# Whole-layer kernel in raw Bass: graph attention over a masked adjacency, then a routed top-2 mixture-of-experts FFN with hand-written semaphores

A Trainium2 kernel in raw Bass, reviewed for correctness before it was run.

## The reference

~~~python
import numpy as np
import jax
import jax.numpy as jnp
def _softmax(x, axis=-1):
    return jax.nn.softmax(x, axis=axis)
def _gelu(x):
    return jax.nn.gelu(x, approximate=True)
def _silu(x):
    return jax.nn.silu(x)
def _sigmoid(x):
    return jax.nn.sigmoid(x)
def _layernorm(x, axis=-1, eps=1e-05):
    m = jnp.mean(x, axis=axis, keepdims=True)
    v = jnp.var(x, axis=axis, keepdims=True)
    return (x - m) / jnp.sqrt(v + eps)
def _scatter_add(tgt, idx, src, axis=0):
    return tgt.at[idx].add(src)
def _segment_sum(src, seg, n):
    return jax.ops.segment_sum(src, seg, n)
kernel_name = 'mk_adj_ffn_d1_adj_r2_d3022d'
def setup_inputs(seed: int=0):
    np.random.seed(seed)
    _w = jnp.asarray
    def _rec_inputs():
        import jax
        import jax.numpy as jnp
        _gk = jax.random.key(seed)
        x = -0.0005207 + 1.001 * jax.random.normal(jax.random.fold_in(_gk, 1), (2048, 128), jnp.float32)
        _w = (1.0 + jnp.arange(2048, dtype=jnp.float32)) ** (-0.5)
        _w = _w / _w.mean()
        _pij = jnp.clip(0.00195312 * _w[:, None] * _w[None, :], 0.0, 1.0)
        _a = jax.random.uniform(jax.random.fold_in(_gk, 2), (2048, 2048)) < _pij
        adj = _a.astype(jnp.int32)
        return (x, adj)
    x, adj = _rec_inputs()
    def _L0_gnn_setup():
        import jax, jax.numpy as jnp
        import numpy as np
        N = 4096
        D_IN = 128
        D_OUT = 128
        NEG_INF = -9000000000000000.0
        key = jax.random.key(seed)
        k1, k2, k3, k4 = jax.random.split(key, 4)
        node_features = jax.random.normal(k1, (N, D_IN), dtype=jnp.float32)
        adjacency_matrix = jax.random.randint(k2, (N, N), 0, 2, dtype=jnp.int32)
        W = jax.random.normal(k3, (D_OUT, D_IN), dtype=jnp.float32) / np.sqrt(D_IN)
        b_W = jnp.zeros((D_OUT,), dtype=jnp.float32)
        a_vec = jax.random.normal(k4, (2 * D_OUT,), dtype=jnp.float32) / np.sqrt(2 * D_OUT)
        b_a = jnp.zeros((1,), dtype=jnp.float32)
        return {'node_features': node_features, 'adjacency_matrix': adjacency_matrix, 'W': W, 'b_W': b_W, 'a_vec': a_vec, 'b_a': b_a}
    _L0_gnn_all = _L0_gnn_setup()
    _L0_gnn_in = {k: v for k, v in _L0_gnn_all.items() if k in ('W', 'b_W', 'a_vec', 'b_a')}
    del _L0_gnn_all
    def _L0_ffn_setup():
        import jax, jax.numpy as jnp
        import numpy as np
        D_IN, D_HID, D_OUT = (128, 256, 128)
        N_EXPERTS, TOP_K = (64, 2)
        B, S = (8, 2048)
        key = jax.random.key(seed)
        ks = jax.random.split(key, 8)
        scale_in = 1.0 / np.sqrt(D_IN)
        scale_hid = 1.0 / np.sqrt(D_HID)
        return {'x': jax.random.normal(ks[0], (B, S, D_IN), dtype=jnp.float32), 'Wr': jax.random.uniform(ks[1], (D_IN, N_EXPERTS), jnp.float32, -scale_in, scale_in), 'br': jax.random.uniform(ks[2], (N_EXPERTS,), jnp.float32, -scale_in, scale_in), 'W1': jax.random.uniform(ks[3], (N_EXPERTS, D_IN, D_HID), jnp.float32, -scale_in, scale_in), 'b1': jax.random.uniform(ks[4], (N_EXPERTS, D_HID), jnp.float32, -scale_in, scale_in), 'W2': jax.random.uniform(ks[5], (N_EXPERTS, D_HID, D_OUT), jnp.float32, -scale_hid, scale_hid), 'b2': jax.random.uniform(ks[6], (N_EXPERTS, D_OUT), jnp.float32, -scale_hid, scale_hid)}
    _L0_ffn_all = _L0_ffn_setup()
    _L0_ffn_in = {k: v for k, v in _L0_ffn_all.items() if k in ('Wr', 'br', 'W1', 'b1', 'W2', 'b2')}
    del _L0_ffn_all
    return {'x': x, 'adj': adj, 'L0_gnn_W': _L0_gnn_in['W'], 'L0_gnn_b_W': _L0_gnn_in['b_W'], 'L0_gnn_a_vec': _L0_gnn_in['a_vec'], 'L0_gnn_b_a': _L0_gnn_in['b_a'], 'L0_ffn_Wr': _L0_ffn_in['Wr'], 'L0_ffn_br': _L0_ffn_in['br'], 'L0_ffn_W1': _L0_ffn_in['W1'], 'L0_ffn_b1': _L0_ffn_in['b1'], 'L0_ffn_W2': _L0_ffn_in['W2'], 'L0_ffn_b2': _L0_ffn_in['b2']}
def reference(x, adj, L0_gnn_W, L0_gnn_b_W, L0_gnn_a_vec, L0_gnn_b_a, L0_ffn_Wr, L0_ffn_br, L0_ffn_W1, L0_ffn_b1, L0_ffn_W2, L0_ffn_b2):
    import jax
    import jax.numpy as jnp
    def _L0_gnn_ref(node_features, adjacency_matrix, W, b_W, a_vec, b_a):
        import jax, jax.numpy as jnp
        import numpy as np
        N = 4096
        D_IN = 128
        D_OUT = 128
        NEG_INF = -9000000000000000.0
        h = node_features @ W.T + b_W
        a1, a2 = (a_vec[:D_OUT], a_vec[D_OUT:])
        e = (h @ a1)[:, None] + (h @ a2)[None, :] + b_a[0]
        e = jnp.where(e > 0, e, 0.2 * e)
        scores = jnp.where(adjacency_matrix > 0, e, jnp.float32(NEG_INF))
        attention = jax.nn.softmax(scores, axis=1)
        h_prime = attention @ h
        return h_prime
    def _L0_ffn_ref(x, Wr, br, W1, b1, W2, b2):
        import jax, jax.numpy as jnp
        import numpy as np
        D_IN, D_HID, D_OUT = (128, 256, 128)
        N_EXPERTS, TOP_K = (64, 2)
        B, S = (8, 2048)
        Bx, Sx, D = x.shape
        xf = x.reshape(-1, D)
        T = xf.shape[0]
        E = Wr.shape[1]
        logits = xf @ Wr + br
        topk_logits, topk_idx = jax.lax.top_k(logits, TOP_K)
        gates = jax.nn.softmax(topk_logits, axis=1)
        combine = jnp.zeros((T, E), xf.dtype).at[jnp.arange(T)[:, None], topk_idx].add(gates)
        out = jnp.zeros((T, W2.shape[-1]), xf.dtype)
        for e in range(E):
            h = jax.nn.relu(xf @ W1[e] + b1[e])
            y = h @ W2[e] + b2[e]
            out = out + combine[:, e:e + 1] * y
        return out.reshape(Bx, Sx, -1)
    x = x + _L0_gnn_ref(_layernorm(x, axis=-1), adj, L0_gnn_W, L0_gnn_b_W, L0_gnn_a_vec, L0_gnn_b_a)
    x = x + _L0_ffn_ref(_layernorm(x, axis=-1)[None], L0_ffn_Wr, L0_ffn_br, L0_ffn_W1, L0_ffn_b1, L0_ffn_W2, L0_ffn_b2)[0]
    return x
_drawn_inputs = setup_inputs
def setup_inputs(seed=0):
    import zlib
    import numpy as np
    out = dict(_drawn_inputs(seed))
    spreads = {'L0_gnn_b_W': (0.0, 0.1)}
    factors = {'L0_ffn_b1': 4.594}
    for name, (base, spread) in spreads.items():
        noise = np.random.default_rng([zlib.crc32(name.encode()), seed]).standard_normal(out[name].shape)
        drawn = base * np.exp(spread * noise) if base else spread * noise
        out[name] = jnp.asarray(drawn.astype(out[name].dtype))
    for name, factor in factors.items():
        out[name] = (out[name] * factor).astype(out[name].dtype)
    return out
~~~

## The kernel

A first version; none has passed the check yet.

The kernel runs both layers in one program. Attention is software-pipelined over 16 row tiles, with a shifted leaky-ReLU softmax that also covers rows without neighbours. Each token is then routed to its two experts: ranks are counted with matmuls, rows are scattered into a DRAM table grouped by expert, and 96 tiles of 128 rows stream through a three-stage PE loop. Results are scattered back by token id and added to the residual, and retired attention buffers are reused to stay within SBUF.

~~~python
from contextlib import ExitStack
import concourse.bass as bass
from concourse import mybir
def build(nc, x, adj, w, w_t, b_w, a_vec, b_a, wr, br, w1b, w2, b2, out):
    F32, BF16, I32, U32 = mybir.dt.float32, mybir.dt.bfloat16, mybir.dt.int32, mybir.dt.uint32
    ALU, ACT = mybir.AluOpType, mybir.ActivationFunctionType
    AX = mybir.AxisListType
    P = 128
    N, D = x.shape
    T = N // P
    E = wr.shape[1]
    HID = w2.shape[2] * P
    HB = HID // P
    TOPK = 2
    GRP = 4
    NG = T // GRP
    CB = 4
    W1W = HID + HB
    ROW = D + 2
    ID_COL, GATE_COL = D, D + 1
    MAX_TILES = TOPK * N // P + E - 1
    U = 4
    TILES = -(-MAX_TILES // U) * U
    assert TILES <= P
    EPS = 1e-5
    SLOPE = 0.2
    PENALTY = -(2.0 ** 53)
    SKIP = 1 << 20
    LOWEST = -3.0e38
    ctx = ExitStack()
    with ctx:
        def sb(name, shape, dt=F32):
            return ctx.enter_context(nc.sbuf_tensor(name, shape, dt))
        def sem(name):
            return ctx.enter_context(nc.semaphore(name))
        table = nc.dram_tensor("table", (E * N, ROW), F32, kind="Internal").ap()
        result = nc.dram_tensor("result", (TOPK * N, D), F32, kind="Internal").ap()
        adj_r = sb("adj_r", [P, 4, N], I32)
        z_r = sb("z_r", [P, 3, N])
        pen = sb("pen", [P, N], BF16)
        pt_r = sb("pt_r", [P, 2, T, P])
        trow = sb("trow", [P, N])
        h = sb("h", [P, T, D + 2])
        s8 = sb("s8", [P, T])
        xs = sb("xs", [P, T, D])
        w2s = sb("w2s", [P, E, HB, D])
        store_row = sb("store_row", [P, U], I32)
        rows_out = sb("rows_out", [P, NG, GRP, TOPK, ROW])
        x2T = sb("x2T", [P, GRP * P])
        ident = sb("ident", [P, P])
        before = sb("before", [P, P], BF16)
        upto = sb("upto", [P, P], BF16)
        ones = sb("ones", [P, P], BF16)
        iota_e = sb("iota_e", [P, E])
        iota_i = sb("iota_i", [P, E], I32)
        pidx_i = sb("pidx_i", [P, 1], I32)
        pidx = sb("pidx", [P, 1])
        ids = sb("ids", [P, T, TOPK], I32)
        expo = sb("expo", [P, T])
        w_s = sb("w_s", [P, D])
        wt_s = sb("wt_s", [P, D + 1])
        a_s = sb("a_s", [P, 2])
        a_sum = sb("a_sum", [P, 1])
        a2rep = sb("a2rep", [P, P])
        bwrep = sb("bwrep", [P, P])
        a2w = sb("a2w", [P, P])
        bw_c = sb("bw_c", [P, 1])
        hbias = sb("hbias", [P, D + 1])
        ba_s = sb("ba_s", [P, 1])
        wr_s = sb("wr_s", [P, E])
        br_s = sb("br_s", [P, E])
        b2_s = sb("b2_s", [E, D])
        st = sb("st", [P, T, 6])
        mv = sb("mv", [P, T, 2])
        ve = sb("ve", [P, T])
        rstd = sb("rstd", [P, T])
        st2 = sb("st2", [P, T, 6])
        mv2 = sb("mv2", [P, T, 2])
        ve2 = sb("ve2", [P, T])
        rstd2 = sb("rstd2", [P, T])
        tmax = sb("tmax", [P, T])
        r8 = sb("r8", [P, T])
        v2 = sb("v2", [P, T])
        c_lo = sb("c_lo", [P, T])
        c_hi = sb("c_hi", [P, T])
        rinv = sb("rinv", [P, T])
        lg = sb("lg", [P, GRP, E])
        top8 = sb("top8", [P, GRP, 8])
        idx8 = sb("idx8", [P, GRP, 8], U32)
        idxf = sb("idxf", [P, GRP, TOPK])
        hot = sb("hot", [P, TOPK, GRP, E])
        both = sb("both", [P, T, E], BF16)
        cnt = sb("cnt", [P, NG + 1, E], BF16)
        cnt_t = sb("cnt_t", [P, 2, E], BF16)
        rk = sb("rk", [P, TOPK, GRP, E])
        rank = sb("rank", [P, TOPK, GRP])
        posf = sb("posf", [P, TOPK, GRP])
        pos = sb("pos", [P, NG, TOPK, GRP], I32)
        gd = sb("gd", [P, GRP])
        ge = sb("ge", [P, GRP])
        gs = sb("gs", [P, GRP])
        gate = sb("gate", [P, TOPK, GRP])
        cm = sb("cm", [P, TOPK, GRP, E])
        comb = sb("comb", [P, T, E])
        crow = sb("crow", [P, E])
        ci = sb("ci", [E, 1], I32)
        ci2 = sb("ci2", [E, 1], I32)
        ntf = sb("ntf", [E, 1])
        ntrep = sb("ntrep", [E, P], BF16)
        erow = sb("erow", [P, E])
        strow = sb("strow", [P, E])
        tg = sb("tg", [P, E])
        t_e = sb("t_e", [P, 1])
        t_hot = sb("t_hot", [P, E])
        t_junk = sb("t_junk", [P, 2, E])
        t_c = sb("t_c", [P, 1])
        t_s = sb("t_s", [P, 1])
        t_k = sb("t_k", [P, 1])
        t_last = sb("t_last", [P, 1])
        t_start = sb("t_start", [P, 1])
        t_ec = sb("t_ec", [P, 1])
        t_vals = sb("t_vals", [P, 3])
        z_flat = z_r[:, :, :].rearrange("p s n -> p (s n)")
        ends = [0]
        def carve(width):
            ends.append(ends[-1] + U * width)
            return z_flat[:, ends[-2]:ends[-1]].rearrange("p (u w) -> p u w", u=U)
        w1s = carve(W1W)
        rows_in = carve(ROW)
        xgT = carve(P)
        hT = carve(HB * P).rearrange("p u (b i) -> p u b i", b=HB)
        ys = carve(D)
        rest = z_flat[:, ends[-1]:ends[-1] + 6 * P].rearrange("p (k i) -> p k i", k=6)
        t_rep, etab, skip = rest[:, 0:3, :], rest[:, 3:5, :].bitcast(I32), rest[:, 5, :]
        xh = z_r[:, 0, :].rearrange("p (t d) -> p t d", t=T)
        xhT = z_r[:, 1, :]
        fill = z_r[:, 2, 0:ROW]
        combT = adj_r[0:E, 2, :].bitcast(F32)
        zl = adj_r[:, 0:2, :].bitcast(F32).rearrange("p k (t d) -> p k t d", t=T)
        bank = [ctx.enter_context(nc.psum_tensor(f"bank{i}", [P, 512], F32)) for i in range(8)]
        OB, M0, M1 = bank[4:6], bank[6], bank[7]
        d_x = [sem(f"d_x{i}") for i in range(4)]
        d_small = sem("d_small")
        d_br = sem("d_br")
        d_w2 = sem("d_w2")
        d_adj = [sem(f"d_adj{i}") for i in range(4)]
        d_fill = sem("d_fill")
        d_put = sem("d_put")
        s_const = sem("s_const")
        s_pool = sem("s_pool")
        s_fill = sem("s_fill")
        s_prep = sem("s_prep")
        s_stat = sem("s_stat")
        s_rstd = sem("s_rstd")
        s_norm = sem("s_norm")
        s_xT = sem("s_xT")
        s_xTs = sem("s_xTs")
        s_wa = sem("s_wa")
        s_was = sem("s_was")
        s_tr = sem("s_tr")
        s_trs = sem("s_trs")
        s_h = sem("s_h")
        s_hs = sem("s_hs")
        s_pen = sem("s_pen")
        s_z = sem("s_z")
        s_s8 = sem("s_s8")
        s_rv = sem("s_rv")
        s_lo = sem("s_lo")
        s_hi = sem("s_hi")
        s_low = sem("s_low")
        s_lk = sem("s_lk")
        s_pt = sem("s_pt")
        s_ea = sem("s_ea")
        s_o = sem("s_o")
        s_ri = sem("s_ri")
        s_x1 = sem("s_x1")
        s_st2 = sem("s_st2")
        s_mv2 = sem("s_mv2")
        s_ve2 = sem("s_ve2")
        s_rstd2 = sem("s_rstd2")
        s_row = sem("s_row")
        s_x2t = sem("s_x2t")
        s_x2s = sem("s_x2s")
        s_lgp = sem("s_lgp")
        s_lg = sem("s_lg")
        s_dve = sem("s_dve")
        s_gd = sem("s_gd")
        s_ge = sem("s_ge")
        s_gate = sem("s_gate")
        s_hot = sem("s_hot")
        s_both = sem("s_both")
        s_cnt = sem("s_cnt")
        s_rk = sem("s_rk")
        s_pos = sem("s_pos")
        s_comb = sem("s_comb")
        s_pl = sem("s_pl")
        s_ct = sem("s_ct")
        s_cts = sem("s_cts")
        s_b2 = sem("s_b2")
        s_base = sem("s_base")
        s_tp = sem("s_tp")
        s_tt = sem("s_tt")
        s_tab = sem("s_tab")
        e_w = [sem(f"e_w{i}") for i in range(U)]
        e_r = [sem(f"e_r{i}") for i in range(U)]
        e_put = [sem(f"e_put{i}") for i in range(U)]
        e_xt = sem("e_xt")
        e_xts = sem("e_xts")
        e_h = sem("e_h")
        e_ha = sem("e_ha")
        e_hb = sem("e_hb")
        e_y = sem("e_y")
        e_ys = sem("e_ys")
        e_id = sem("e_id")
        d_z = [sem(f"d_z{i}") for i in range(4)]
        s_f1 = sem("s_f1")
        s_f2 = sem("s_f2")
        d_out = sem("d_out")
        SMALL = 9 * 16
        block = ctx.enter_context(nc.Block())
        def xp(u):
            return bank[u % 2][:, 0:P]
        def hp(u, b):
            return bank[2 + 2 * b + u % 2][:, 0:P]
        def yp(u):
            return bank[6 + u % 2][:, 0:D]
        def low(t):
            return adj_r[:, t % 4, :].bitcast(F32)
        @block.sync
        def _(sp):
            xt = x.rearrange("(t p) d -> p t d", p=P)
            sp.dma_start(xs[:, 0:4, :], xt[:, 0:4, :]).then_inc(d_x[0], 16)
            sp.dma_start(adj_r[:, 0, :], adj[0:P, :]).then_inc(d_adj[0], 16)
            for c in range(1, 4):
                sp.dma_start(xs[:, 4 * c:4 * c + 4, :], xt[:, 4 * c:4 * c + 4, :]).then_inc(d_x[c], 16)
            for t in range(1, T):
                if t >= 4:
                    sp.wait_ge(s_lk, t - 3)
                sp.dma_start(adj_r[:, t % 4, :], adj[t * P:(t + 1) * P, :]).then_inc(d_adj[t % 4], 16)
                if t == 4:
                    sp.wait_ge(s_fill, 3)
                    sp.dma_start(table.rearrange("(e n) w -> n e w", e=E)[0:P, :, :],
                                 fill.rearrange("p (e w) -> p e w", e=1).to_broadcast([P, E, ROW])
                                 ).then_inc(d_fill, 16)
            sp.dma_start(w2s[:, :, :, :], w2).then_inc(d_w2, 16)
            sp.wait_ge(s_tab, 3)
            for u in range(U):
                if u == 0:
                    sp.wait_ge(d_put, 16 * TOPK * T)
                e = sp.value_load(etab[0:1, 0, u:u + 1], min_val=0, max_val=E - 1)
                r = sp.value_load(etab[0:1, 1, u:u + 1], min_val=0, max_val=E * N - P)
                sp.dma_start(rows_in[:, u, :], table[bass.ds(r, P), :]).then_inc(e_r[u], 16)
                sp.dma_start(w1s[:, u, :], w1b[bass.ds(e, 1), :, :].rearrange("e p w -> p (e w)")).then_inc(e_w[u], 16)
            with sp.Fori(1, TILES // U) as i:
                for u in range(U):
                    e = sp.value_load(etab[0:1, 0, bass.ds(i * U + u, 1)], min_val=0, max_val=E - 1)
                    r = sp.value_load(etab[0:1, 1, bass.ds(i * U + u, 1)], min_val=0, max_val=E * N - P)
                    sp.wait_ge(e_put[u], i * 16)
                    sp.dma_start(rows_in[:, u, :], table[bass.ds(r, P), :]).then_inc(e_r[u], 16)
                    sp.dma_start(w1s[:, u, :], w1b[bass.ds(e, 1), :, :].rearrange("e p w -> p (e w)")).then_inc(e_w[u], 16)
            for u in range(U):
                sp.wait_ge(e_put[u], 16 * (TILES // U))
            zt = result.rearrange("(k t p) d -> p k t d", k=TOPK, p=P)
            for c in range(4):
                for k in range(TOPK):
                    sp.dma_start(zl[:, k, 4 * c:4 * c + 4, :], zt[:, k, 4 * c:4 * c + 4, :]).then_inc(d_z[c], 16)
            ot = out.rearrange("(t p) d -> p t d", p=P)
            for c in range(4):
                sp.wait_ge(s_f2, c + 1)
                sp.dma_start(ot[:, 4 * c:4 * c + 4, :], xs[:, 4 * c:4 * c + 4, :]).then_inc(d_out, 16)
            sp.wait_ge(d_out, 64)
        @block.gpsimd
        def _(pool):
            def link(ins, n=[0]):
                n[0] += 1
                ins.then_inc(s_pl, 1)
                pool.wait_ge(s_pl, n[0])
            pool.memset(expo[:, :], -0.5)
            link(pool.memset(ident[:, :], 0.0))
            pool.affine_select(out=ident[:, :], in_=ident[:, :], compare_op=ALU.not_equal, fill=1.0,
                               base=0, pattern=[[-1, P]], channel_multiplier=1).then_inc(s_const, 1)
            pool.memset(fill, 0.0).then_inc(s_fill, 1)
            pool.wait_ge(s_fill, 1)
            pool.memset(fill[:, ID_COL:ID_COL + 1].bitcast(I32), SKIP).then_inc(s_fill, 2)
            pool.memset(h[:, :, D + 1:D + 2], 1.0).then_inc(s_pool, 1)
            link(pool.memset(ones[:, :], 1.0))
            pool.affine_select(out=before[:, :], in_=ones[:, :], compare_op=ALU.is_gt, fill=0.0,
                               base=0, pattern=[[1, P]], channel_multiplier=-1).then_inc(s_pool, 1)
            pool.affine_select(out=upto[:, :], in_=ones[:, :], compare_op=ALU.is_ge, fill=0.0,
                               base=0, pattern=[[1, P]], channel_multiplier=-1).then_inc(s_pool, 1)
            pool.iota(iota_i[:, :], pattern=[[1, E]], base=0, channel_multiplier=0)
            pool.iota(ids[:, :, :], pattern=[[P, T], [N, TOPK]], base=0, channel_multiplier=1)
            link(pool.iota(pidx_i[:, :], pattern=[[1, 1]], base=0, channel_multiplier=1))
            pool.tensor_copy(iota_e[:, :], iota_i[:, :])
            pool.tensor_copy(pidx[:, :], pidx_i[:, :])
            pool.memset(cnt[:, 0, :], 0.0).then_inc(s_pool, 1)
            pool.wait_ge(s_stat, 1)
            pool.tensor_tensor(rstd[:, :], ve[:, :], expo[:, :], ALU.pow).then_inc(s_rstd, 1)
            def rstd_of(t):
                pool.wait_ge(s_mv2, t + 1)
                pool.tensor_scalar(ve2[:, t:t + 1], mv2[:, t, 1:2], EPS, None, ALU.add).then_inc(s_ve2, 1)
                pool.wait_ge(s_ve2, t + 1)
                pool.tensor_tensor(rstd2[:, t:t + 1], ve2[:, t:t + 1], expo[:, 0:1], ALU.pow).then_inc(s_rstd2, 1)
            def counts(q):
                pool.wait_ge(s_both, q + 1)
                b = both[:, q * GRP:(q + 1) * GRP, :]
                link(pool.tensor_tensor(cnt_t[:, :, :], b[:, 0:2, :], b[:, 2:4, :], ALU.add))
                link(pool.tensor_tensor(cnt_t[:, 0, :], cnt_t[:, 0, :], cnt_t[:, 1, :], ALU.add))
                pool.tensor_tensor(cnt[:, q + 1, :], cnt[:, q, :], cnt_t[:, 0, :], ALU.add).then_inc(s_cnt, 1)
            def place(t):
                q, g = t // GRP, t % GRP
                pool.wait_ge(s_pos, q + 1)
                for k in range(TOPK):
                    pool.indirect_dma_start(table[:, :], bass.IndirectOffsetOnAxis(pos[:, q, k, g:g + 1], 0),
                                            rows_out[:, q, g, k, :], None).then_inc(d_put, 16)
            def combine(q):
                pool.wait_ge(s_gate, q + 1)
                for k in range(TOPK):
                    ins = pool.tensor_tensor(cm[:, k, :, :], hot[:, k, :, :],
                                             gate[:, k, :].rearrange("p (g e) -> p g e", e=1).to_broadcast([P, GRP, E]), ALU.mult)
                link(ins)
                pool.tensor_tensor(comb[:, GRP * q:GRP * q + GRP, :], cm[:, 0, :, :], cm[:, 1, :, :], ALU.add).then_inc(s_comb, 1)
            for s in range(3, T + 12):
                if 0 <= s - 3 < T:
                    rstd_of(s - 3)
                if s == 12:
                    pool.wait_ge(d_fill, 16)
                for q in range(NG):
                    if s == GRP * q + 10:
                        counts(q)
                    if s == GRP * q + 12:
                        place(GRP * q)
                        combine(q)
                    if GRP * q + 12 < s < GRP * q + 12 + GRP:
                        place(s - 12)
            limit = pool.alloc_register("last_result_row")
            pool.reg_mov(limit, TOPK * N - 1)
            for u in range(U):
                pool.wait_ge(e_ys, u + 1)
                pool.wait_ge(e_id, u + 1)
                pool.indirect_dma_start(result[:, :], bass.IndirectOffsetOnAxis(store_row[:, u:u + 1], 0),
                                        ys[:, u, :], None, bounds_check=limit, oob_is_err=False).then_inc(e_put[u], 16)
            tile = pool.alloc_register("tiles_stored")
            pool.reg_mov(tile, U + 1)
            with pool.Fori(1, TILES // U) as i:
                for u in range(U):
                    pool.wait_ge(e_ys, tile)
                    pool.wait_ge(e_id, tile)
                    pool.reg_add(tile, tile, 1)
                    pool.indirect_dma_start(result[:, :], bass.IndirectOffsetOnAxis(store_row[:, u:u + 1], 0),
                                            ys[:, u, :], None, bounds_check=limit, oob_is_err=False).then_inc(e_put[u], 16)
        @block.scalar
        def _(act):
            for dst, src in ((w_s[:, :], w), (wt_s[:, 0:D], w_t),
                             (a_s[:, :], a_vec),
                             (bw_c[:, :], b_w.rearrange("(p o) -> p o", o=1)),
                             (hbias[:, 0:D], b_w.rearrange("(o d) -> o d", o=1).to_broadcast([P, D])),
                             (ba_s[:, :], b_a.rearrange("(o d) -> o d", o=1).to_broadcast([P, 1])),
                             (wr_s[:, :], wr),
                             (br_s[:, :], br.rearrange("(o d) -> o d", o=1).to_broadcast([P, E])),
                             (b2_s[:, :], b2)):
                act.dma_start(dst, src).then_inc(d_small, 16)
            for b in range(4):
                act.wait_ge(s_xT, b + 1)
                act.activation(xhT[:, 512 * b:512 * b + 512], bank[b][:, :], ACT.Copy).then_inc(s_xTs, 1)
            for b in range(4):
                act.wait_ge(s_tr, b + 1)
                act.activation(trow[:, 512 * b:512 * b + 512], bank[b][:, :], ACT.Copy).then_inc(s_trs, 1)
            def scores(t):
                if t == 0:
                    act.wait_ge(s_s8, 1)
                act.wait_ge(s_z, t + 1)
                act.activation(r8[:, t:t + 1], tmax[:, t:t + 1], ACT.Relu, bias=s8[:, t:t + 1], scale=1.0 - SLOPE).then_inc(s_rv, 1)
                act.activation(v2[:, t:t + 1], tmax[:, t:t + 1], ACT.Copy, scale=-SLOPE).then_inc(s_rv, 1)
                act.wait_ge(s_rv, 2 * (t + 1))
                act.activation(c_lo[:, t:t + 1], r8[:, t:t + 1], ACT.Identity, bias=v2[:, t:t + 1], scale=-1.0).then_inc(s_lo, 1)
                act.wait_ge(s_lo, t + 1)
                act.activation(low(t), z_r[:, t % 3, :], ACT.Identity, bias=c_lo[:, t:t + 1], scale=SLOPE).then_inc(s_low, 1)
                act.activation(c_hi[:, t:t + 1], c_lo[:, t:t + 1], ACT.Identity, bias=s8[:, t:t + 1]).then_inc(s_hi, 1)
            def evac(t):
                for b in range(4):
                    act.wait_ge(s_pt, 4 * t + b + 1)
                    if t >= 2:
                        act.wait_ge(s_o, t - 1)
                    act.activation(pt_r[:, t % 2, CB * b:CB * b + CB, :].rearrange("p c i -> p (c i)"),
                                   bank[b][:, :], ACT.Exp).then_inc(s_ea, 1)
            def route_a(q):
                act.wait_ge(s_x2t, q + 1)
                act.activation(x2T[:, :], M0[:, :], ACT.Copy).then_inc(s_x2s, 1)
            def route_b(q):
                act.wait_ge(s_gd, q + 1)
                act.activation(ge[:, :], gd[:, :], ACT.Exp).then_inc(s_ge, 1)
            def route_c(q):
                act.wait_ge(s_ct, q + 1)
                act.activation(combT[:, GRP * P * q:GRP * P * (q + 1)], bank[q][0:E, :], ACT.Copy).then_inc(s_cts, 1)
            for s in range(T + 9):
                if s < T:
                    scores(s)
                if 1 <= s <= T:
                    evac(s - 1)
                for q in range(NG):
                    if s == GRP * q + 9:
                        route_a(q)
                    if s == GRP * q + 11:
                        route_b(q)
            for q in range(NG):
                route_c(q)
            def relu(u, n):
                act.wait_ge(e_h, n)
                act.activation(hT[:, u, 0, :], hp(u, 0), ACT.Relu, bias=w1s[:, u, HID:HID + 1]).then_inc(e_ha, 1)
            def weigh(u, n):
                act.wait_ge(e_y, n)
                act.activation(ys[:, u, :], yp(u), ACT.Copy, scale=rows_in[:, u, GATE_COL:GATE_COL + 1]).then_inc(e_ys, 1)
            for u in range(U):
                relu(u, u + 1)
                if u:
                    weigh(u - 1, u)
            with act.Fori(1, TILES // U) as i:
                for u in range(U):
                    relu(u, i * U + (u + 1))
                    weigh((u - 1) % U, i * U + u)
            weigh(U - 1, TILES)
        @block.vector
        def _(dve):
            chain = [0]
            def link(ins):
                chain[0] += 1
                ins.then_inc(s_dve, 1)
                dve.wait_ge(s_dve, chain[0])
            dve.wait_ge(d_small, SMALL)
            dve.tensor_copy(a2rep[:, :], a_s[:, 1:2].to_broadcast([P, P]))
            dve.tensor_copy(bwrep[:, :], bw_c[:, 0:1].to_broadcast([P, P]))
            dve.tensor_tensor(a_sum[:, :], a_s[:, 0:1], a_s[:, 1:2], ALU.add).then_inc(s_prep, 1)
            for t in range(T):
                if t % 4 == 0:
                    dve.wait_ge(d_x[t // 4], 16)
                ins = dve.bn_stats(st[:, t, :], xs[:, t, :])
            link(ins)
            for t in range(T):
                ins = dve.bn_aggr(mv[:, t, :], st[:, t, :])
            link(ins)
            dve.tensor_scalar(ve[:, :], mv[:, :, 1], EPS, None, ALU.add).then_inc(s_stat, 1)
            dve.wait_ge(s_wa, 1)
            dve.tensor_copy(a2w[:, :], bank[4][:, 0:P])
            dve.tensor_copy(wt_s[:, D:D + 1], bank[5][:, 0:1])
            dve.tensor_tensor(hbias[:, D:D + 1], bank[6][:, 0:1], ba_s[:, :], ALU.add).then_inc(s_was, 1)
            dve.wait_ge(s_rstd, 1)
            dve.wait_ge(s_fill, 3)
            for t in range(T):
                ins = dve.tensor_scalar(xh[:, t, :], xs[:, t, :], mv[:, t, 0:1], rstd[:, t:t + 1], ALU.subtract, ALU.mult)
                if t % 4 == 3:
                    ins.then_inc(s_norm, 1)
            def h_evac(c):
                dve.wait_ge(s_h, c + 1)
                dve.tensor_tensor(h[:, 2 * c:2 * c + 2, 0:D + 1],
                                  bank[(c + 4) % 8][:, 0:2 * (D + 1)].rearrange("p (t d) -> p t d", t=2),
                                  hbias[:, :].rearrange("p (t d) -> p t d", t=1).to_broadcast([P, 2, D + 1]),
                                  ALU.add).then_inc(s_hs, 1)
            def penalty(t):
                dve.wait_ge(d_adj[t % 4], 16 * (t // 4 + 1))
                if t >= 1:
                    dve.wait_ge(s_z, t)
                dve.tensor_scalar(pen[:, :], adj_r[:, t % 4, :], 0, PENALTY, ALU.is_le, ALU.mult).then_inc(s_pen, 1)
            def scores(t):
                if t == 0:
                    dve.wait_ge(s_trs, 4)
                    dve.wait_ge(s_h, 8)
                if t == 2:
                    dve.wait_ge(d_fill, 16)
                if t >= 3:
                    dve.wait_ge(s_pt, 4 * (t - 2))
                dve.wait_ge(s_pen, t + 1)
                dve.tensor_tensor_reduce(out=z_r[:, t % 3, :], in0=pen[:, :], in1=trow[:, :], scale=1.0,
                                         scalar=LOWEST, op0=ALU.add, op1=ALU.max, accum_out=tmax[:, t:t + 1]).then_inc(s_z, 1)
            def leaky(t):
                dve.wait_ge(s_low, t + 1)
                dve.wait_ge(s_hi, t + 1)
                z = z_r[:, t % 3, :]
                dve.scalar_tensor_tensor(z, z, c_hi[:, t:t + 1], low(t), ALU.add, ALU.max).then_inc(s_lk, 1)
            def residual(t):
                dve.wait_ge(s_o, t + 1)
                dve.reciprocal(rinv[:, t:t + 1], OB[t % 2][:, D + 1:D + 2]).then_inc(s_ri, 1)
                dve.wait_ge(s_ri, t + 1)
                dve.scalar_tensor_tensor(xs[:, t, :], OB[t % 2][:, 0:D], rinv[:, t:t + 1], xs[:, t, :],
                                         ALU.mult, ALU.add).then_inc(s_x1, 1)
                dve.wait_ge(s_x1, t + 1)
                dve.bn_stats(st2[:, t, :], xs[:, t, :]).then_inc(s_st2, 1)
                dve.wait_ge(s_st2, t + 1)
                dve.bn_aggr(mv2[:, t, :], st2[:, t, :]).then_inc(s_mv2, 1)
            def norm(t):
                q, g = t // GRP, t % GRP
                dve.wait_ge(s_rstd2, t + 1)
                if g == 0 and q == 0:
                    dve.wait_ge(s_pool, 4)
                dve.tensor_scalar(rows_out[:, q, g, :, 0:D],
                                  xs[:, t, :].rearrange("p (k d) -> p k d", k=1).to_broadcast([P, TOPK, D]),
                                  mv2[:, t, 0:1], rstd2[:, t:t + 1], ALU.subtract, ALU.mult).then_inc(s_row, 1)
            def top2(q):
                dve.wait_ge(s_lgp, q + 1)
                link(dve.tensor_tensor(lg[:, :, :], M1[:, 0:GRP * E].rearrange("p (g e) -> p g e", g=GRP),
                                       br_s[:, :].rearrange("p (g e) -> p g e", g=1).to_broadcast([P, GRP, E]), ALU.add))
                for g in range(GRP):
                    ins = dve.max(top8[:, g, :], lg[:, g, :])
                link(ins)
                dve.tensor_tensor(gd[:, :], top8[:, :, 1], top8[:, :, 0], ALU.subtract).then_inc(s_gd, 1)
                for g in range(GRP):
                    ins = dve.max_index(idx8[:, g, :], top8[:, g, :], lg[:, g, :])
                link(ins)
                link(dve.tensor_copy(idxf[:, :, :], idx8[:, :, 0:TOPK]))
                if q >= 1:
                    dve.wait_ge(s_comb, q)
                for k in range(TOPK):
                    ins = dve.tensor_tensor(hot[:, k, :, :],
                                            iota_e[:, :].rearrange("p (g e) -> p g e", g=1).to_broadcast([P, GRP, E]),
                                            idxf[:, :, k:k + 1].to_broadcast([P, GRP, E]), ALU.is_equal)
                link(ins)
                dve.tensor_tensor(both[:, q * GRP:(q + 1) * GRP, :], hot[:, 0, :, :], hot[:, 1, :, :], ALU.add).then_inc(s_both, 1)
            def place(q):
                dve.wait_ge(s_ge, q + 1)
                link(dve.tensor_scalar(gs[:, :], ge[:, :], 1.0, None, ALU.add))
                link(dve.reciprocal(gate[:, 0, :], gs[:, :]))
                dve.tensor_tensor(gate[:, 1, :], ge[:, :], gate[:, 0, :], ALU.mult).then_inc(s_gate, 1)
                dve.wait_ge(s_rk, q + 1)
                for k in range(TOPK):
                    ins = dve.tensor_tensor(rk[:, k, :, :], M1[:, 256:256 + GRP * E].rearrange("p (g e) -> p g e", g=GRP),
                                            hot[:, k, :, :], ALU.mult)
                link(ins)
                link(dve.tensor_reduce(rank[:, :, :], rk[:, :, :, :], AX.X, ALU.add))
                link(dve.scalar_tensor_tensor(posf[:, :, :], idxf[:, :, :].rearrange("p g k -> p k g"), float(N),
                                              rank[:, :, :], ALU.mult, ALU.add))
                dve.wait_ge(s_gate, q + 1)
                dve.tensor_copy(rows_out[:, q, :, :, ID_COL].bitcast(I32), ids[:, GRP * q:GRP * q + GRP, :])
                dve.tensor_copy(rows_out[:, q, :, :, GATE_COL], gate[:, :, :].rearrange("p k g -> p g k"))
                dve.tensor_copy(pos[:, q, :, :], posf[:, :, :]).then_inc(s_pos, 1)
            def base(q):
                dve.wait_ge(s_b2, q + 1)
                xq = xs[:, GRP * q:GRP * q + GRP, :].rearrange("p g d -> p (g d)")
                dve.tensor_tensor(xq, xq, bank[q][:, :], ALU.add).then_inc(s_base, 1)
            penalty(0)
            for c in range(8):
                h_evac(c)
            dve.wait_ge(s_hs, 8)
            dve.tensor_scalar(s8[:, :], h[:, :, D], 1.0 - SLOPE, None, ALU.mult).then_inc(s_s8, 1)
            for s in range(T + 9):
                if s < T:
                    if s >= 1:
                        penalty(s)
                    scores(s)
                if 1 <= s <= T:
                    leaky(s - 1)
                if 0 <= s - 4 < T:
                    norm(s - 4)
                if 0 <= s - 3 < T:
                    residual(s - 3)
                for q in range(NG):
                    if s == GRP * q + 10:
                        top2(q)
                    if s == GRP * q + 12:
                        place(q)
            dve.wait_ge(s_tp, 1)
            link(dve.tensor_scalar(ci[:, :], M1[0:E, 0:1], float(P - 1), None, ALU.add))
            dve.tensor_copy(crow[:, :], M1[:, E:2 * E])
            link(dve.tensor_scalar(ci2[:, :], ci[:, :], P.bit_length() - 1, None, ALU.arith_shift_right))
            link(dve.tensor_copy(ntf[:, :], ci2[:, :]))
            dve.tensor_copy(ntrep[:, :], ntf[:, :].to_broadcast([E, P])).then_inc(s_tt, 1)
            dve.wait_ge(s_tp, 2)
            link(dve.tensor_copy(strow[:, :], M1[:, 3 * E:4 * E]))
            link(dve.tensor_scalar(tg[:, :], M1[:, 2 * E:3 * E], pidx[:, :], None, ALU.is_le))
            link(dve.tensor_reduce(t_e[:, :], tg[:, :], AX.X, ALU.add))
            link(dve.tensor_scalar(t_hot[:, :], iota_e[:, :], t_e[:, :], None, ALU.is_equal))
            dve.tensor_tensor(t_junk[:, 0, :], t_hot[:, :], crow[:, :], ALU.mult)
            link(dve.tensor_tensor(t_junk[:, 1, :], t_hot[:, :], strow[:, :], ALU.mult))
            dve.tensor_reduce(t_c[:, :], t_junk[:, 0, :], AX.X, ALU.add)
            link(dve.tensor_reduce(t_s[:, :], t_junk[:, 1, :], AX.X, ALU.add))
            dve.tensor_scalar(t_last[:, :], t_c[:, :], float(-P), 0.0, ALU.add, ALU.max)
            link(dve.tensor_tensor(t_k[:, :], pidx[:, :], t_s[:, :], ALU.subtract))
            link(dve.tensor_scalar(t_k[:, :], t_k[:, :], float(P), None, ALU.mult))
            dve.tensor_scalar(t_ec[:, :], t_e[:, :], float(E - 1), None, ALU.min)
            link(dve.tensor_tensor(t_start[:, :], t_k[:, :], t_last[:, :], ALU.min))
            dve.tensor_copy(t_vals[:, 0:1], t_ec[:, :])
            dve.scalar_tensor_tensor(t_vals[:, 1:2], t_ec[:, :], float(N), t_start[:, :], ALU.mult, ALU.add)
            link(dve.tensor_tensor(t_vals[:, 2:3], t_k[:, :], t_start[:, :], ALU.subtract))
            dve.tensor_copy(t_rep[:, :, :], t_vals[:, :].rearrange("p (k o) -> p k o", o=1).to_broadcast([P, 3, P])).then_inc(s_tt, 1)
            for q in range(NG):
                base(q)
            dve.wait_ge(s_tp, 3)
            dve.tensor_copy(etab[:, :, :], M1[:, 0:2 * P].rearrange("p (k o) -> p k o", k=2)).then_inc(s_tab, 1)
            dve.tensor_scalar(skip[:, :], M1[:, 2 * P:3 * P], pidx[:, :], float(SKIP), ALU.is_gt, ALU.mult).then_inc(s_tab, 2)
            def take(u, n, t):
                dve.wait_ge(e_xt, n)
                dve.tensor_copy(xgT[:, u, :], xp(u)).then_inc(e_xts, 1)
                dve.tensor_tensor(store_row[:, u:u + 1], rows_in[:, u, ID_COL:ID_COL + 1].bitcast(I32), skip[:, t],
                                  ALU.add).then_inc(e_id, 1)
            def relu(u, n):
                dve.wait_ge(e_h, n)
                dve.tensor_scalar(hT[:, u, 1, :], hp(u, 1), w1s[:, u, HID + 1:HID + 2], 0.0, ALU.add, ALU.max).then_inc(e_hb, 1)
            dve.wait_ge(s_tab, 3)
            for u in range(U):
                take(u, u + 1, slice(u, u + 1))
                if u:
                    relu(u - 1, u)
            with dve.Fori(1, TILES // U) as i:
                for u in range(U):
                    take(u, i * U + (u + 1), bass.ds(i * U + u, 1))
                    relu((u - 1) % U, i * U + u)
            relu(U - 1, TILES)
            for c in range(4):
                dve.wait_ge(d_z[c], 32)
                xc = xs[:, 4 * c:4 * c + 4, :]
                dve.tensor_tensor(xc, xc, zl[:, 0, 4 * c:4 * c + 4, :], ALU.add).then_inc(s_f1, 1)
                dve.wait_ge(s_f1, c + 1)
                dve.tensor_tensor(xc, xc, zl[:, 1, 4 * c:4 * c + 4, :], ALU.add).then_inc(s_f2, 1)
        @block.tensor
        def _(pe):
            pe.wait_ge(s_prep, 1)
            pe.matmul(bank[4][:, 0:P], w_s[:, :], a2rep[:, :], start=True, stop=True)
            pe.matmul(bank[5][:, 0:1], w_s[:, :], a_s[:, 0:1], start=True, stop=True)
            pe.matmul(bank[6][:, 0:1], bwrep[:, :], a_sum[:, :], start=True, stop=True).then_inc(s_wa, 1)
            pe.wait_ge(s_const, 1)
            for b in range(4):
                pe.wait_ge(s_norm, b + 1)
                for c in range(CB):
                    ins = pe.transpose(bank[b][:, P * c:P * c + P], xh[:, CB * b + c, :], ident[:, :])
                ins.then_inc(s_xT, 1)
            pe.wait_ge(s_was, 1)
            for b in range(4):
                pe.wait_ge(s_xTs, b + 1)
                pe.matmul(bank[b][:, :], a2w[:, :], xhT[:, 512 * b:512 * b + 512], start=True, stop=True).then_inc(s_tr, 1)
            for c in range(8):
                if c >= 4:
                    pe.wait_ge(s_trs, c - 3)
                for j in range(2):
                    t = 2 * c + j
                    ins = pe.matmul(bank[(c + 4) % 8][:, j * (D + 1):(j + 1) * (D + 1)], xhT[:, P * t:P * t + P],
                                    wt_s[:, :], start=True, stop=True)
                ins.then_inc(s_h, 1)
            def turn(t):
                pe.wait_ge(s_lk, t + 1)
                for b in range(4):
                    if t == 0:
                        pe.wait_ge(s_hs, 8)
                    else:
                        pe.wait_ge(s_ea, 4 * (t - 1) + b + 1)
                    for c in range(CB):
                        j = CB * b + c
                        ins = pe.transpose(bank[b][:, P * c:P * c + P], z_r[:, t % 3, P * j:P * j + P], ident[:, :])
                    ins.then_inc(s_pt, 1)
            def attend(t):
                if t >= 2:
                    pe.wait_ge(s_x1, t - 1)
                for j in range(T):
                    b = j // CB
                    if j % CB == 0:
                        pe.wait_ge(s_ea, 4 * t + b + 1)
                    ins = pe.matmul(OB[t % 2][:, 0:D + 2], pt_r[:, t % 2, j, :], h[:, j, :], start=(j == 0), stop=(j == T - 1))
                ins.then_inc(s_o, 1)
            def route_a(q):
                pe.wait_ge(s_row, GRP * (q + 1))
                if q >= 1:
                    pe.wait_ge(s_x2s, q)
                for g in range(GRP):
                    ins = pe.transpose(M0[:, P * g:P * g + P], rows_out[:, q, g, 0, 0:D], ident[:, :])
                ins.then_inc(s_x2t, 1)
            def route_b(q):
                pe.wait_ge(s_x2s, q + 1)
                if q >= 1:
                    pe.wait_ge(s_pos, q)
                for g in range(GRP):
                    ins = pe.matmul(M1[:, E * g:E * g + E], x2T[:, P * g:P * g + P], wr_s[:, :], start=True, stop=True)
                ins.then_inc(s_lgp, 1)
            def route_c(q):
                pe.wait_ge(s_both, q + 1)
                if q >= 1:
                    pe.wait_ge(s_cnt, q)
                    pe.wait_ge(s_pos, q)
                for g in range(GRP):
                    rows = [(before, both[:, GRP * q + g, :]), (ones, cnt[:, q, :])] + [(ones, both[:, GRP * q + j, :]) for j in range(g)]
                    for n, (lt, r) in enumerate(rows):
                        ins = pe.matmul(M1[:, 256 + E * g:256 + E * g + E], lt[:, :], r, start=(n == 0), stop=(n == len(rows) - 1))
                ins.then_inc(s_rk, 1)
            def route_d(q):
                pe.wait_ge(s_comb, q + 1)
                for g in range(GRP):
                    ins = pe.transpose(bank[q][0:E, P * g:P * g + P], comb[:, GRP * q + g, :], ident[:, :])
                ins.then_inc(s_ct, 1)
            def route_e(q):
                pe.wait_ge(s_cts, q + 1)
                for g in range(GRP):
                    ins = pe.matmul(bank[q][:, P * g:P * g + P], combT[:, P * (GRP * q + g):P * (GRP * q + g + 1)], b2_s[:, :], start=True, stop=True)
                ins.then_inc(s_b2, 1)
            for s in range(T + 9):
                if s < T:
                    turn(s)
                if 1 <= s <= T:
                    attend(s - 1)
                for q in range(NG):
                    if s == GRP * q + 8:
                        route_a(q)
                    if s == GRP * q + 9:
                        route_b(q)
                    if s == GRP * q + 10:
                        route_c(q)
            pe.wait_ge(s_cnt, NG)
            pe.wait_ge(s_pos, NG)
            total = cnt[:, NG, :]
            pe.matmul(M1[0:E, 0:1], total, ones[:, 0:1], start=True, stop=True)
            pe.matmul(M1[:, E:2 * E], ones[:, :], total, start=True, stop=True).then_inc(s_tp, 1)
            for q in range(NG):
                route_d(q)
            pe.wait_ge(s_tt, 1)
            pe.matmul(M1[:, 2 * E:3 * E], ntrep[:, :], upto[0:E, 0:E], start=True, stop=True)
            pe.matmul(M1[:, 3 * E:4 * E], ntrep[:, :], before[0:E, 0:E], start=True, stop=True).then_inc(s_tp, 1)
            for q in range(NG):
                route_e(q)
            pe.wait_ge(s_tt, 2)
            for k in range(3):
                ins = pe.matmul(M1[:, P * k:P * k + P], t_rep[:, k, :], ident[:, :], start=True, stop=True)
            ins.then_inc(s_tp, 1)
            def take(u, w, read=None):
                pe.wait_ge(e_r[u], w)
                if read is not None:
                    pe.wait_ge(e_xts, read)
                pe.transpose(xp(u), rows_in[:, u, 0:D], ident[:, :]).then_inc(e_xt, 1)
            def up(u, n, w, read=None):
                pe.wait_ge(e_w[u], w)
                pe.wait_ge(e_xts, n)
                if read is not None:
                    pe.wait_ge(e_ha, read)
                    pe.wait_ge(e_hb, read)
                for b in range(HB):
                    ins = pe.matmul(hp(u, b), w1s[:, u, P * b:P * b + P], xgT[:, u, :], start=True, stop=True)
                ins.then_inc(e_h, 1)
            def down(u, n, e, read=None):
                pe.wait_ge(e_ha, n)
                pe.wait_ge(e_hb, n)
                if read is not None:
                    pe.wait_ge(e_ys, read)
                for b in range(HB):
                    ins = pe.matmul(yp(u), hT[:, u, b, :], e[b], start=(b == 0), stop=(b == HB - 1))
                ins.then_inc(e_y, 1)
            def w2_of(e):
                return [w2s[:, bass.ds(e, 1), b, :].rearrange("p e d -> p (e d)") for b in range(HB)]
            def expert(t):
                return pe.value_load(etab[0:1, 0, t], min_val=0, max_val=E - 1)
            pe.wait_ge(d_w2, 16)
            pe.wait_ge(s_tab, 3)
            pe.wait_ge(s_base, NG)
            for s in range(U):
                take(s, 16, s - 1 if s >= 2 else None)
                if s >= 1:
                    up(s - 1, s, 16, s - 2 if s >= 3 else None)
                if s >= 2:
                    down(s - 2, s - 1, w2_of(expert(slice(s - 2, s - 1))))
            with pe.Fori(1, TILES // U) as i:
                for u in range(U):
                    e = expert(bass.ds(i * U + (u - 2), 1))
                    take(u, i * 16 + 16, i * U + (u - 1))
                    up((u - 1) % U, i * U + u, i * 16 + (16 if u else 0), i * U + (u - 2))
                    down((u - 2) % U, i * U + (u - 1), w2_of(e), i * U + (u - 3))
            up(U - 1, TILES, 16 * (TILES // U), TILES - 2)
            down(U - 2, TILES - 1, w2_of(expert(slice(TILES - 2, TILES - 1))), TILES - 3)
            down(U - 1, TILES, w2_of(expert(slice(TILES - 1, TILES))), TILES - 2)
def kernel(**inputs):
    import numpy as np
    import concourse.bacc as bacc
    from concourse.bass_utils import run_bass_kernel_spmd
    a = {k: np.asarray(v) for k, v in inputs.items()}
    e, d, hid = a["L0_ffn_W1"].shape
    b1 = a["L0_ffn_b1"].reshape(e, hid // 128, 128).transpose(0, 2, 1)
    arrays = {
        "x": a["x"],
        "adj": a["adj"],
        "w": a["L0_gnn_W"],
        "w_t": a["L0_gnn_W"].T,
        "b_w": a["L0_gnn_b_W"],
        "a_vec": a["L0_gnn_a_vec"].reshape(2, d).T,
        "b_a": a["L0_gnn_b_a"],
        "wr": a["L0_ffn_Wr"],
        "br": a["L0_ffn_br"],
        "w1b": np.concatenate([a["L0_ffn_W1"], b1], axis=2),
        "w2": a["L0_ffn_W2"].reshape(e, hid // 128, 128, d).transpose(2, 0, 1, 3),
        "b2": a["L0_ffn_b2"],
    }
    arrays = {k: np.ascontiguousarray(v) for k, v in arrays.items()}
    nc = bacc.Bacc("TRN2", target_bir_lowering=False, num_devices=1)
    aps = [nc.dram_tensor(f"in_{k}", v.shape, mybir.dt.from_np(v.dtype), kind="ExternalInput").ap() for k, v in arrays.items()]
    out = nc.dram_tensor("out", a["x"].shape, mybir.dt.float32, kind="ExternalOutput").ap()
    build(nc, *aps, out)
    r = run_bass_kernel_spmd(nc, [{f"in_{k}": v for k, v in arrays.items()}], core_ids=[0])
    return r.results[0]["out"]
~~~

## The check

The check is the build for the chip, then a run in the instruction-level simulator with its race detector on. The run must end, and the outputs must be finite and agree with the reference within bounds. The ways it can end:

A. it passes
B. a data race: two accesses to the same memory (SBUF, PSUM or DRAM) that nothing orders, a PSUM bank conflict among them
C. a semaphore race: a wait that different increments can meet, or an increment or clear that is not ordered with a wait and can change what the wait sees
D. deadlock or hang: instructions wait on each other for ever, whether the build finds the cycle, the simulator stops, or the run times out
E. NaN or inf turns up in an output or on the way
F. wrong values: finite, but they differ from the reference by more than the check allows
G. a read of memory that was never written or still holds another tile's data, or an access out of bounds
H. the build refuses the kernel: no space, an operand or instruction that the hardware rules do not allow, or a check of the builder such as low-precision accumulation
I. the chip stops the program with an error

## The review, before the run

**SBUF.** The declared tensors add up to about 211,480 bytes per partition. The Trainium skill's SBUF page gives 224 KiB less 16 KiB of descriptor scratch, which is 212,992. Padding small tensors to 32 bytes costs about 600 more. It fits, but narrowly. The carved part of `z_r` ends at 3600 + 768 = 4368 of 6144 floats.

**Attention ring.**
- `adj_r[t % 4]` is reloaded after `s_lk >= t-3`, which is `leaky(t-4)`, the last reader of `low(t-4)`.
- `z_r[t % 3]` is rewritten after `s_pt >= 4*(t-2)`, which is `turn(t-3)`. Slots 0 and 1 (`xh`, `xhT`) are protected by `s_trs` and `s_h`; slot 2 (`fill`) by `d_fill`.
- `pt_r` waits on `s_o >= t-1`, and `OB[t % 2]` on `s_x1 >= t-1`.
- Banks 0–3 are refilled only after `s_ea`. No two engines meet in a bank.

**Step offsets.** `norm(s-4)`, `residual(s-3)`, the routing steps at 4q+8 to 4q+12 and Pool's own schedule were walked for q = 0..3. Most waits are met by an earlier step on another engine, or by an earlier instruction of the same step; PE's `s_lk` wait in `turn(s)` is met by `leaky(s)` in DVE's step s+1. No cycle was found.

**M1 sharing.** `route_c` waits on `s_both`, after the logits were read. `route_b(q)` waits on `s_pos >= q`, after the ranks were read. Accumulation groups in that bank run one after another.

**Same-engine dependencies.** DVE, ACT and Pool read-after-write pairs use `link`, a self-wait or a path through another engine. For example, column D of `hbias` is ordered by `s_was`, then PE, then `s_h`. The ones column of `h` is ordered by Pool program order, `s_rstd` and `s_norm`.

**Rows without neighbours.** The adjacency is sparse, so these rows occur. There z is exactly -2^53, because trow is lost below the ulp of 2^30. `c_lo` is 0.2f·2^53, `low` is exactly 0, and the other branch is hugely negative. Every exp is 1, so the row is uniform, as in the reference. This needs the scale applied as fp32, which the ScalarE page states.

**Routing.** `before` gives exclusive ranks and `cnt` holds at most 16, exact in bf16. The fill covers rows 0..127 of each expert.
- With count below 128, the tile reads filled rows whose id is `SKIP`.
- With count 200, tile 1 starts at 72 and masks its first 56 rows.
- Padding tiles use expert 63, start 0, and mask every row.

No unwritten table row is read, and each result id is written once.

**Expert loop.** Let n be the one-based tile. PE does `take(n)`, `up(n-1)`, `down(n-2)`, and the bank-reuse waits are n-2, n-3 and n-4.
- `e_w` uses `i * 16` when u = 0, since that tile belongs to the previous trip.
- DVE and ACT trail by one tile, and the epilogue finishes 95 and 96.
- `e_put[u]` ends at 24·16 = 384, which SP awaits.
- `rows_in`, `w1s`, `store_row` and `ys` are reused only behind `e_put[u]`, directly or through `e_r`.

**DMA counts.** `d_small` is 9·16 = 144, `d_put` is 32·16 = 512 and each `d_z` is 32. Each is awaited only at its full total, so a partial count cannot satisfy the wait.

**Numerics.** Matmuls on data are fp32 and gates follow the two-way softmax. `base` adds the combined `b2`. Only a near-tie in the logits could change a route, and that is improbable.

**Least trusted place.** The scatters `pool.indirect_dma_start(table[:, :], ...)` and those into `result` run unordered with each other. Their rows are disjoint by construction, but a detector that charged each one with the whole tensor would object. Next are the SBUF margin and `pool.wait_ge(e_ys, tile)`, which waits on a register that `reg_add` rewrites. The direct use reads the register at each wait, so it should not go stale.

Chances: A 56%, B 14%, C 3%, D 4%, E 3%, F 5%, G 3%, H 11%, I 1%.

Forecast: A

## The result

The version passed the check.

## Why

No earlier try and no run with a part left out is shown. The explanation below is read from the code, and the pass agrees with it. The slips named are not run.

**Expert loop on PE.** In one-based tiles, each step does `take(n)`, `up(n-1)` and `down(n-2)`. The banks alternate in pairs. The three reuse waits are therefore tile n-2 for `xp`, n-3 for `hp` and n-4 for `yp`, and the loop passes `i * U + (u - 1)`, `i * U + (u - 2)` and `i * U + (u - 3)`.

The delicate term is `i * 16 + (16 if u else 0)`. At u = 0, `up` works on slot 3 with the load of the previous trip, so its wait is `i * 16`. With 16 more, PE would stop in `up`, ahead of the matmuls, relu, `down` and scatter of that tile. SP's next load of slot 3 stands behind `sp.wait_ge(e_put[u], i * 16)`, which needs that scatter. PE would wait for SP and SP for PE. With 16 less at u = 1..3, that wait would already be met by the previous trip's load of `w1s`.

**Slot reuse.** A scatter's `e_put[u]` follows `e_ys` and `e_id`. `e_ys` follows `e_y`, which follows both relus and both up-projections. One wait on SP therefore covers `rows_in` and `w1s`. `ys`, `store_row`, `xgT` and `hT` follow, because their next writers depend on the next load or on later PE work. There are 96 tiles in 24 trips, so each `e_put[u]` ends at the awaited 384.

**Table in DRAM.** Pool passes `pool.wait_ge(d_fill, 16)` before its first scatter, so the fill cannot overwrite a placed row. SP reads only after `d_put` reaches 512, the full total of 32 scatters. Only 128 rows per expert are filled. That is enough, because a tile starts at min(128k, max(count-128, 0)).

**Overlapping last tiles.** With count 200, the second tile starts at 72 and repeats rows 72..127. The mask value is 128 - 72 = 56, so its first 56 rows get `SKIP` added and fall beyond `limit`. Without the mask, two scatters would write the same `result` rows with nothing placed between them to order them. Padding tiles have a mask value of at least 128 and store nothing.

**Overlaid buffers.** The carved tiles, `combT` and `zl` reuse `z_r` and `adj_r`. `combT` is written after `s_ct`, which follows `pe.wait_ge(s_pos, NG)` and so the last `place` on DVE, hence the last `leaky`. The first loads into `w1s` and `rows_in` wait for `s_tab` at 3, reached only when both the +1 and the +2 have arrived.

**Attention numerics.** In a row without neighbours z is exactly -2^53. `c_lo` becomes 0.2f·2^53, `low` cancels to 0, and every exponential is 1, as in the reference. This needs the same rounded 0.2 in `scale=-SLOPE` and `scale=SLOPE`. A slightly different constant in one would leave a residue of a huge size, and the exponential would overflow or vanish.

**Counts in bf16.** A token picks an expert at most once, so a partition's count is at most 16 and an expert has at most 16 tiles. Both are exact.

**Space.** The tensors add up to 211,480 bytes per partition, before padding, against about 208 KiB.

The pass does not settle how the detector accounts for the indirect scatters, only that it accepted these. It does not show how close the outputs lie to the bounds, or how near any two router logits came.

## On a chip

The pass leaves open how real DMA timing and real ScalarE and GPSIMD arithmetic act on this program: the Trainium skill's page "DMA: Bandwidth & Descriptors" says that nothing orders DMAs across the 16 engines, so the kernel rests on its full completion counts and on disjoint scatter rows, both read from the code. Nothing shown tells how accurate the `ALU.pow` step on GPSIMD is on silicon.

## The review in hindsight

The review forecast A and was right. What decided it was the count of the expert loop: tiles numbered from one, the waits at n-2, n-3 and n-4, the odd `i * 16` for `e_w` at u = 0, and the closing total of 384. The worked cases of the masked row without neighbours and of a count of 200 closed the numerical and ordering risks in the same way.

Its space sum is right. The 14% on a race came from how a detector might charge an indirect scatter, which no line of the code could settle.

One real weakness: the doubt over `pool.wait_ge(e_ys, tile)` was put aside with "should not go stale", a guess about how the register is read. Tying it to `pool.reg_mov(tile, U + 1)` and the single `reg_add` per step would at least have shown that the intended values run from 5 to 96.

The same-engine pairs were also covered in one general sentence with two examples. The `cnt` chain on Pool, where `counts(q+1)` reads what `counts(q)` wrote without a `link` of its own, was not named. There the order comes from later self-waits on Pool, such as the `link` in `combine(q)`, and from the later `s_comb` through `top2` and `s_both`.

## What to carry to other kernels

In a software-pipelined loop, number the work items from one and write each wait as an item number, then check the steps where a stage still works on the previous trip's slot. When a last tile is pulled back to overlap the one before it, check that the repeated rows are masked before the store, since DMAs are not ordered among themselves. When DMAs in flight together share a semaphore, await it only at their full total, because a partial count does not say which transfer has landed. When buffers are overlaid on retired ones, find for each the last reader of the old content on each engine and the wait that puts the new writer behind it.
